# A change to a kernel

A Trainium2 kernel in Tile. Each change is traced through the code before it is run; then its result is given, and at the end why.

## The inputs

From the reference program:

~~~python
kernel_name = 'mk_xattn_ffn_d4_seqx_r8_67eef4'
~~~

The reference program's inputs, by name, type and shape:

~~~text
x: float32 [1, 1024, 128]
ctx_1024: float32 [1, 6404, 128]
mask_BxS2_bk0: bool [1, 6404]
L0_xattn_g1: float32 [128]
L0_xattn_b1: float32 [128]
L0_xattn_g2: float32 [128]
L0_xattn_b2: float32 [128]
L0_xattn_Wq: float32 [128, 1024]
L0_xattn_Wkv: float32 [128, 2048]
L0_xattn_Wout: float32 [1024, 128]
L0_ffn_gate_w: float32 [15, 128]
L0_ffn_fc1_w: float32 [15, 256, 128]
L0_ffn_fc1_b: float32 [15, 256]
L0_ffn_geglu_mult: float32 [15, 128]
L0_ffn_fc2_w: float32 [15, 128, 128]
L0_ffn_fc2_b: float32 [15, 128]
L0_ffn_s_fc1_w: float32 [512, 128]
L0_ffn_s_fc1_b: float32 [512]
L0_ffn_s_geglu_mult: float32 [256]
L0_ffn_s_fc2_w: float32 [128, 256]
L0_ffn_s_fc2_b: float32 [128]
L1_xattn_q_w: float32 [128, 128]
L1_xattn_q_b: float32 [128]
L1_xattn_k_w: float32 [128, 128]
L1_xattn_k_b: float32 [128]
L1_xattn_v_w: float32 [128, 128]
L1_xattn_v_b: float32 [128]
L1_xattn_out_w: float32 [128, 128]
L1_xattn_out_b: float32 [128]
L1_ffn_wr: float32 [128, 8]
L1_ffn_br: float32 [8]
L1_ffn_w1: float32 [8, 128, 512]
L1_ffn_b1: float32 [8, 512]
L1_ffn_w2: float32 [8, 512, 128]
L1_ffn_b2: float32 [8, 128]
L2_xattn_Wq: float32 [128, 128]
L2_xattn_Wk: float32 [128, 128]
L2_xattn_Wv: float32 [128, 128]
L2_xattn_Wo: float32 [128, 128]
L2_ffn_gate_w: float32 [512, 128]
L2_ffn_up_w: float32 [512, 128]
L2_ffn_down_w: float32 [128, 512]
L2_ffn_s_in: float32 [1]
L2_ffn_s_in_down: float32 [1]
L3_xattn_Wq: float32 [128, 128]
L3_xattn_bq: float32 [128]
L3_xattn_Wk: float32 [128, 128]
L3_xattn_bk: float32 [128]
L3_xattn_Wv: float32 [128, 128]
L3_xattn_bv: float32 [128]
L3_ffn_router_w: float32 [128, 8]
L3_ffn_w1: float32 [8, 128, 512]
L3_ffn_b1: float32 [8, 512]
L3_ffn_w2: float32 [8, 512, 128]
L3_ffn_b2: float32 [8, 128]
L3_ffn_gamma: float32 [8, 128]
L3_ffn_beta: float32 [8, 128]
~~~

## The kernel

This version passes the check below. Parts that the changes do not touch are left out, as marked.

~~~python
from contextlib import ExitStack
import numpy as np
import concourse.bass as bass
import concourse.tile as tile
from concourse import bass_isa, mybir
from concourse.bass import ds, ts
from concourse.masks import make_identity
F32 = mybir.dt.float32
F32R = mybir.dt.float32r
BF16 = mybir.dt.bfloat16
I32 = mybir.dt.int32
U8 = mybir.dt.uint8
# ... lines 13 to 15 left out
PSUM = bass.MemoryType.PSUM
P = 128
S = 1024
NT = S // P
HALF = 512
D = 128
NC = 6404
NH = 16
MASKED = -1.0e20
def chunks(n, size):
    return [(i, min(size, n - i)) for i in range(0, n, size)]
class Net:
    def __init__(self, ctx, tc, a, out):
        self.tc, self.nc, self.a, self.out = tc, tc.nc, a, out
        nc = self.nc
        self.const = ctx.enter_context(tc.tile_pool(name="const", bufs=1))
        self.small = ctx.enter_context(tc.tile_pool(name="small", bufs=3))
        self.xp = ctx.enter_context(tc.tile_pool(name="xp", bufs=1))
        self.ps_o = self.ps_s = self.ps_m = self.ps_pair = None
        self.ident = self.const.tile([P, P], F32, name="ident")
        make_identity(nc, self.ident)
        self.identb = self.const.tile([P, P], BF16, name="identb")
# ... lines 38 to 42 left out
        self.cols = self.const.tile([P, a["cols"].shape[1]], F32, name="cols")
# ... lines 44 to 46 left out
    def col(self, name, i=0, n=1):
        at = COLS[name][0] + i
        return self.cols[:, at : at + n]
    def o_tile(self):
        return self.ps_o.tile([P, 2, HALF], F32, tag="o", name="o_ps")
    def s_tile(self):
        return self.ps_s.tile([P, 2, HALF], F32, tag="s", name="s_ps")
    def m_tile(self):
        if self.ps_pair is not None:
            return self.pair_tile()[:, 0]
        return self.ps_m.tile([P, HALF], F32, tag="m", name="m_ps")
    def pair_tile(self):
        return self.ps_pair.tile([P, 2, HALF], F32, tag="pair", name="pair_ps")
    def common_banks(self, st):
        tc = self.tc
        self.ps_pair = None
        self.ps_o = st.enter_context(tc.tile_pool(name="ps_o", bufs=1, space=PSUM))
        self.ps_s = st.enter_context(tc.tile_pool(name="ps_s", bufs=2, space=PSUM))
        self.ps_m = st.enter_context(tc.tile_pool(name="ps_m", bufs=2, space=PSUM))
    def rstd(self, var, eps, n, rows=P):
# ... lines 67 to 72 left out
    def stats(self, src, n, rows=P):
        nc = self.nc
        st = self.small.tile([P, NT, 6], F32, tag="st", name="st")
# ... lines 76 to 80 left out
    def layernorm(self, dst, src, n, eps=1e-5, rows=P):
# ... lines 82 to 89 left out
    def transposed(self, src, n, rows=P):
# ... lines 91 to 96 left out
    def normed(self):
        nc = self.nc
        xn = self.xp.tile([P, NT, D], F32, tag="xn", name="xn")
        xnT = self.xp.tile([P, S], F32, tag="xnT", name="xnT")
        self.layernorm(xn, self.x, NT)
        for half in range(2):
# ... lines 103 to 107 left out
        for half in range(2):
# ... lines 109 to 117 left out
        for c0, n in chunks(NC // P * P, 4 * P):
# ... lines 119 to 129 left out
    def attn0(self):
        nc, tc, a = self.nc, self.tc, self.a
        ET = mybir.EngineType
        NK = NC + S
        DH = 64
        PAIRS = NH // 2
        HT = NT // 2
        blocks = chunks(NK, HALF)
        keys = chunks(NK, P)
        NB, NKT = len(blocks), len(keys)
        with ExitStack() as st:
            ps_o = st.enter_context(tc.tile_pool(name="a0ps_o", bufs=1, space=PSUM))
            ps_x = st.enter_context(tc.tile_pool(name="a0ps_x", bufs=2, space=PSUM))
            ps_b = st.enter_context(tc.tile_pool(name="a0ps_b", bufs=1, space=PSUM))
            self.ps_pair = None
            self.ps_m = st.enter_context(tc.tile_pool(name="a0ps_m", bufs=1, space=PSUM))
            def x_tile():
                return ps_x.tile([P, 2, HALF], F32, tag="x", name="x_ps")
            big = st.enter_context(tc.tile_pool(name="a0big", bufs=1))
            kvT = big.tile([P, NK], F32, name="kvT")
            kT = [big.tile([P, NK], F32, name=f"kT{i}") for i in range(2)]
            kTb = big.tile([P, NK], BF16, name="kTb")
# ... lines 152 to 155 left out
            mneg = big.tile([P, HT, P], F32, name="mneg")
# ... lines 157 to 161 left out
            with tc.tile_pool(name="a0raw", bufs=3) as rawp:
                lat = self.xp.tile([P, NT, D], F32, tag="xn", name="lat")
                self.layernorm(lat, self.x, NT)
                latn = self.xp.tile([P, NT, D], F32, tag="xnT", name="latn")
# ... lines 166 to 169 left out
                nc.scalar.activation(
                    kvT[:, NC:], m.rearrange("p h q -> p (h q)"), AF.Identity,
                    scale=self.col("g2"), bias=self.col("b2"),
# ... lines 173 to 209 left out
            pr = st.enter_context(tc.tile_pool(name="a0p", bufs=2))
# ... lines 211 to 213 left out
            ws, qs, qbs, mxs, rows_of, accs = {}, {}, {}, {}, {}, {}
# ... lines 215 to 241 left out
            def make_v(p, c0):
                some = keys[c0 : c0 + 4]
# ... lines 244 to 270 left out
            def max_to_rows(u):
                low = self.small.tile([P, HT, 2], F32, tag="low0", name="low0", bufs=2)
                high = self.small.tile([P, HT, 2], BF16, tag="high0", name="high0", bufs=2)
                nc.vector.tensor_reduce(low, mxs.pop(u), AX.X, ALU.max, negate=True)
                nc.vector.tensor_copy(high, low)
                parts = mneg.rearrange("p t (g r) -> p t g r", r=64)
# ... lines 277 to 304 left out
            def sums(u, c, pt):
                n = keys[c][1]
                if c < 2:
                    accs[u, c] = pr.tile([P, 2, HALF], F32, tag=f"acc{c}", name=f"acc{c}")
                on = 0 if c % 5 in (0, 2, 4) else 1
                eng = nc.gpsimd if on == 0 else nc.vector
                acc = accs[u, on]
# ... lines 312 to 315 left out
            def values(c, o, pt):
                n = keys[c][1]
                for g in range(2):
                    cols = slice(64 * g, 64 * g + 64)
                    nc.tensor.matmul(
                        o[cols], v[:n, c, cols], pt[:n, g], start=c == 0, stop=c == NKT - 1
                    )
            def finish(u, o):
                p, half = divmod(u, 2)
                ob = pr.tile([P, HALF], F32, tag="ob", name="ob", bufs=1)
# ... lines 326 to 328 left out
                for i in range(2):
                    for g in range(2):
                        cols = slice(64 * g, 64 * g + 64)
# ... lines 332 to 419 left out
    def ranks_below(self, pool, sc, n, k):
# ... lines 421 to 435 left out
        flat = "p t e f -> p (t e f)"
# ... lines 437 to 468 left out
        for half in range(2):
# ... lines 470 to 480 left out
    def ffn0(self):
        nc, tc, a = self.nc, self.tc, self.a
        E = 15
        with ExitStack() as st:
            self.common_banks(st)
            wp = st.enter_context(tc.tile_pool(name="f0w", bufs=1))
# ... lines 487 to 489 left out
            w2 = wp.tile([P, E, D], F32, name="w2")
# ... lines 491 to 504 left out
            xn, xnT = self.normed()
# ... lines 506 to 526 left out
            shared = [
# ... lines 528 to 555 left out
    def attn_softmax(self, ctxT, L, bo=None):
        nc, tc, a = self.nc, self.tc, self.a
        ET = mybir.EngineType
        blocks = chunks(NC, HALF)
        keys = chunks(NC, P)
        NB, NK = len(blocks), len(keys)
        NKP = NK * P
# ... lines 563 to 565 left out
        scale = 8.0**-0.5
        with ExitStack() as st:
            self.ps_pair = st.enter_context(tc.tile_pool(name=f"a{L}ps_m", bufs=2, space=PSUM))
            ps_x = st.enter_context(tc.tile_pool(name=f"a{L}ps_x", bufs=1, space=PSUM))
            ps_y = st.enter_context(tc.tile_pool(name=f"a{L}ps_y", bufs=1, space=PSUM))
            ps_o = st.enter_context(tc.tile_pool(name=f"a{L}ps_o", bufs=1, space=PSUM))
            dram = st.enter_context(
                tc.tile_pool(name=f"a{L}dram", bufs=1, space=bass.MemoryType.DRAM)
            )
            big = st.enter_context(tc.tile_pool(name=f"a{L}big", bufs=1))
            pr = st.enter_context(tc.tile_pool(name=f"a{L}p", bufs=2))
            kd = dram.tile([2, P, NC], F32, name="kd")
            qd = dram.tile([2, P, S], F32, name="qd")
            kS = [big.tile([P, NKP], F32R, name=f"kS{i}") for i in range(2)]
            qS = [big.tile([P, S], F32R, name=f"qS{i}") for i in range(2)]
            kb = big.tile([P, NC], BF16, name="kb")
            v = big.tile([P, NK, NH * VW + 24], F32, name="v")
            qbf = big.tile([P, S], BF16, name="qbf")
            mneg = big.tile([P, NT, P], F32, name="mneg")
            wq = big.tile([P, P], F32, name="wq")
            wk = big.tile([P, P], F32, name="wk")
            wv = big.tile([P, P], F32, name="wv")
# ... lines 588 to 614 left out
            xn, xnT = self.normed()
# ... lines 616 to 629 left out
            q32 = pr.tile([P, S], F32, tag="px", name="q32", bufs=3)
# ... lines 631 to 639 left out
            def load_parts(p):
                for g in range(2):
# ... lines 642 to 644 left out
                    for i in range(4):
# ... lines 646 to 649 left out
                        nc.sync.dma_start(
                            out=kS[p % 2][r : r + 8, :NC].bitcast(F32), in_=kd[i // 2, f]
                        )
            mxs, qzs = {}, {}
            def max_group(p, i):
                if i == 0:
                    mxs[p] = pr.tile([P, NT, NB, 2], F32, tag="mx", name="mx", bufs=2)
                    qzs[p] = pr.tile([P, S], BF16, tag="qz", name="qz")
                    nc.gpsimd.tensor_scalar_mul(qzs[p], qbf, self.col("pair", p))
                b, t = divmod(i, NT)
                at, n = blocks[b]
                m = self.pair_tile()
                for g in range(2):
                    r = slice(64 * g, 64 * g + 64)
                    nc.tensor.matmul(
                        m[:, g, :n], qzs[p][r, ts(t, P)], kb[r, at : at + n],
# ... lines 666 to 668 left out
            def max_found(p):
                nc.vector.tensor_reduce(
                    mneg.rearrange("p t (g r) -> p t g r", r=64)[:, :, :, 32],
                    mxs.pop(p).rearrange("p t b g -> p t g b"), AX.X, ALU.max, negate=True,
                )
            def max_to_rows(p):
                m = self.pair_tile()
                for t in range(NT):
                    nc.tensor.transpose(m[:, t // 4, ts(t % 4, P)], mneg[:, t], self.ident)
                q = qS[p % 2]
                nc.vector.tensor_tensor(
                    q, m.rearrange("p h q -> p (h q)"), q.bitcast(F32), ALU.add
                )
            for b0 in range(0, NB, 2):
                some = blocks[b0 : b0 + 2]
                at = some[0][0]
                n = sum(w for _, w in some)
                s = ps_x.tile([P, 2, HALF], F32, tag="x", name="x_ps")
                flat = s.rearrange("p h q -> p (h q)")
                for j, (c0, w) in enumerate(some):
                    nc.tensor.matmul(
                        s[:, j, :w], wk, ctxT[:, c0 : c0 + w], start=True, stop=True
                    )
                bk = self.col(f"L{L}_bk")
                nc.scalar.activation(kb[:, at : at + n], flat[:, :n], AF.Identity, bias=bk)
                k32 = pr.tile([P, 2 * HALF], F32, tag="px", name="k32", bufs=3)
                nc.scalar.activation(k32[:, :n], flat[:, :n], AF.Identity, bias=bk)
                kh = pr.tile([P, 2 * HALF], F32, tag="px", name="kh", bufs=3)
                nc.gpsimd.tensor_copy(kh[:, :n].bitcast(F32R), k32[:, :n])
                nc.gpsimd.tensor_tensor(k32[:, :n], k32[:, :n], kh[:, :n], ALU.subtract)
                nc.sync.dma_start(out=kd[0, :, at : at + n], in_=kh[:, :n])
                nc.sync.dma_start(out=kd[1, :, at : at + n], in_=k32[:, :n])
                for i in range(b0 * NT, (b0 + len(some)) * NT):
# ... lines 702 to 705 left out
            for c0 in range(0, NK, 8):
                some = keys[c0 : c0 + 8]
                s = ps_x.tile([P, 2, HALF], F32, tag="x", name="x_ps")
                sv = s.rearrange("p b (c d) -> p (b c) d", d=D)
                for j, (at, n) in enumerate(some):
                    nc.tensor.matmul(
                        sv[:n, j], ctxT[:, at : at + n], wv, start=True, stop=True
                    )
                full = sum(n == P for _, n in some)
                for j0, j1, n in ((0, full, P), (full, len(some), some[-1][1])):
                    if j0 < j1:
                        nc.scalar.copy(
                            v4[:n, c0 + j0 : c0 + j1, :, :8],
                            sv[:n, j0:j1].rearrange("p c (h d) -> p c h d", d=8),
                        )
            max_to_rows(0)
            per_pair = NB * NT
# ... lines 723 to 725 left out
            def more_max():
                p, i = divmod(made[0], per_pair)
# ... lines 728 to 731 left out
                if i == per_pair - 1:
                    max_found(p)
                    later.setdefault(step + 2, []).append(lambda: max_to_rows(p))
            def values(p, c, o, pts):
                n = keys[c][1]
                for j in range(4):
                    h = p + PAIRS * (j % 2)
                    nc.tensor.matmul(
                        o[32 * j : 32 * j + 32], v[:n, c, ds(VW * h, 32)], pts[j][:n],
                        start=c == 0, stop=c == NK - 1,
                    )
            def out_of_banks(o):
                ob = pr.tile([P, HALF], F32, tag="ob", name="ob")
                nc.scalar.copy(ob, o)
                dr = pr.tile([P, 16], F32, tag="dr", name="dr")
                dd = dram.tile([4, HALF], F32, tag="dd", name="dd", bufs=2)
                nc.sync.dma_start(
                    out=dd, in_=ob.rearrange("(j r) n -> j r n", r=32)[:, 8]
                )
                nc.sync.dma_start(out=dr, in_=dd.rearrange("j (a e) -> (j a) e", e=16))
                return ob, dr
            def inverted(dr):
                nc.vector.reciprocal(dr, dr)
                rr = pr.tile([4, HALF], F32, tag="rr", name="rr")
                rd = dram.tile([4, HALF], F32, tag="rd", name="rd", bufs=2)
                nc.sync.dma_start(out=rd.rearrange("j (a e) -> (j a) e", e=16), in_=dr)
                nc.sync.dma_start(out=rr, in_=rd)
                return rr
            def normalized(ob, rr):
                m = self.m_tile()
                nc.tensor.matmul(m, sel, rr, start=True, stop=True)
                nc.vector.tensor_tensor(ob, m, ob, ALU.mult)
            def projected(p, ob):
                y = self.pair_tile()
                for i in range(4):
                    for half in range(2):
                        r = slice(64 * half, 64 * half + 64)
                        nc.tensor.matmul(
                            y[:, half, ts(i, P)], ob[r, ts(i, P)], wo[r, p],
# ... lines 771 to 773 left out
                nc.vector.tensor_tensor(x, y.rearrange("p h q -> p (h q)"), x, ALU.add)
            def finish(p, o, at):
                got = {}
                def first():
                    got["ob"], got["dr"] = out_of_banks(o)
                def second():
                    got["rr"] = inverted(got["dr"])
                def third():
                    normalized(got["ob"], got["rr"])
                def fourth():
                    projected(p, got["ob"])
                first()
# ... lines 786 to 790 left out
            step = 0
            waiting = []
            accs = {}
            for _ in range(ahead):
                more_max()
            tiles = []
            for p in range(PAIRS):
                accs[p] = None
                pending = [(c, j) for c in range(NK) for j in range(4)]
                place = {}
                for c in range(NK):
                    for what in order[c % 3]:
                        if what == "M":
                            more_max()
                        elif what == "S":
                            two = (len(place) % 3) == 0
                            some = [pending.pop(0) for _ in range(2 if two else 1)]
                            n = keys[some[0][0]][1]
                            if two:
                                s = ps_x.tile([P, 2, HALF], F32, tag="x", name="x_ps")
                                pt = pr.tile([P, 2, HALF], F32, tag="px", name="px", bufs=3)
                            else:
                                s = ps_y.tile([P, 1, HALF], F32, tag="y", name="y_ps")
                                pt = pr.tile([P, 1, HALF], F32, tag="py", name="py", bufs=3)
                            for i, (c1, j) in enumerate(some):
                                half, g = divmod(j, 2)
                                r = slice(64 * g, 64 * g + KR)
                                nc.tensor.matmul(
                                    s[:, i], kS[p % 2][r, ts(c1, P)],
                                    qS[p % 2][r, ts(half, HALF)], start=True, stop=True,
                                )
                                place[c1, j] = pt[:, i]
                            nc.scalar.activation(pt[:n], s[:n], AF.Exp)
                        elif waiting:
                            pp, cc, pts = waiting.pop(0)
                            if accs[pp] is None:
                                accs[pp] = ps_o.tile([P, HALF], F32, tag="o", name="o_ps")
                            values(pp, cc, accs[pp], pts)
                            if cc == NK - 1:
                                finish(pp, accs[pp], step)
                    waiting.append((p, c, [place[c, j] for j in range(4)]))
                    if made[0] < per_pair + ahead + (step + 1) * per_pair / NK:
                        more_max()
                    for f in later.pop(step, ()):
                        f()
                    step += 1
            pp, cc, pts = waiting.pop(0)
            values(pp, cc, accs[pp], pts)
            finish(pp, accs[pp], step)
# ... lines 840 to 842 left out
        self.ps_pair = None
    def hidden(self, hp, xnT, w1, b1, e):
        nc = self.nc
        h = hp.tile([P, 4, S], F32, tag="h", name="h")
        for k in range(4):
            s = self.s_tile()
            for half in range(2):
                nc.tensor.matmul(
                    s[:, half], w1[:, ts(k, P)], xnT[:, ts(half, HALF)], start=True, stop=True
                )
            nc.scalar.activation(
                h[:, k], s.rearrange("p h q -> p (h q)"), AF.Gelu, bias=self.col(b1, 4 * e + k)
            )
        return h
    def expert_weights(self, wp, L, e):
        w1 = wp.tile([P, 512], F32, tag="w1", name="w1")
        w2 = wp.tile([P, 4, D], F32, tag="w2", name="w2")
        self.nc.sync.dma_start(out=w1, in_=self.a[f"L{L}_ffn_w1"][e])
        self.nc.scalar.dma_start(
            out=w2, in_=self.a[f"L{L}_ffn_w2"][e].rearrange("(k f) d -> f k d", f=P)
        )
        return w1, w2
    def ffn1(self):
        nc, tc, a = self.nc, self.tc, self.a
        E = 8
        with ExitStack() as st:
            self.common_banks(st)
            cp = st.enter_context(tc.tile_pool(name="f1c", bufs=1))
            wp = st.enter_context(tc.tile_pool(name="f1w", bufs=3))
            hp = st.enter_context(tc.tile_pool(name="f1h", bufs=2))
# ... lines 873 to 876 left out
            nc.sync.dma_start(out=br, in_=a["L1_ffn_br"].partition_broadcast(P))
            nc.sync.dma_start(out=b2, in_=a["L1_ffn_b2"])
            xn, xnT = self.normed()
            sc = cp.tile([P, NT, E], F32, name="sc")
            nc.vector.tensor_tensor(
                sc, self.router(xnT, wr, E), br.unsqueeze(1).to_broadcast([P, NT, E]), ALU.add
            )
            cw = self.ranks_below(cp, sc, E, 1)
            cT = self.weights_transposed(cp, cw, E)
            self.add_projected(cT, b2)
            for e in range(E):
                w1, w2 = self.expert_weights(wp, 1, e)
                h = self.hidden(hp, xnT, w1, "L1_b1", e)
                for half in range(2):
                    y = self.m_tile()
                    for i in range(4):
                        for k in range(4):
                            nc.tensor.matmul(
                                y[:, ts(i, P)], h[:, k, ts(4 * half + i, P)], w2[:, k],
                                start=k == 0, stop=k == 3,
                            )
# ... lines 898 to 915 stand in the diff
            for t, name in ((wq, "wq"), (wk, "wk"), (wv, "wv"), (wo, "wo")):
# ... lines 917 to 1033 stand in the diff
        nc.vector.tensor_reduce(m, w, AX.X, ALU.max, apply_absolute_value=True)
        gs = sp.tile([P, 1], F32, name=name + "s")
        nc.gpsimd.partition_all_reduce(gs, m, P, bass_isa.ReduceOp.max)
        nc.vector.reciprocal(gs, gs)
        nc.vector.tensor_scalar_mul(gs, gs, 448.0 * 6.0)
        return gs
    def inverse(self, sp, gs, name):
        r = sp.tile([P, 1], F32, name=name)
        self.nc.vector.reciprocal(r, gs)
        return r
    def quantize(self, qp, w, n, gs, igs):
        nc = self.nc
        nb = n // 16
        wb = w.rearrange("p (b s) -> p b s", s=16)
        def sm(tag):
            return qp.tile([P, 64], F32, tag=tag, name=tag)[:, :nb]
        sc, dq, tmp, c = sm("sc"), sm("dq"), sm("tmp"), sm("c")
        nc.vector.tensor_reduce(sc, wb, AX.X, ALU.max, apply_absolute_value=True)
        nc.vector.tensor_scalar(sc, sc, 1.0 / 6.0, gs, ALU.mult, ALU.mult)
        nc.vector.tensor_scalar(sc, sc, 448.0, 0.0, ALU.min, ALU.max)
        nc.vector.tensor_single_scalar(
            c.bitcast(I32), sc.bitcast(I32), 0x7F800000, ALU.bitwise_and
        )
        nc.vector.tensor_scalar(c, c, 2.0**-6, 1.5 * 2.0**20, ALU.max, ALU.mult)
        nc.vector.tensor_tensor(tmp, sc, c, ALU.add)
        nc.vector.tensor_tensor(tmp, tmp, c, ALU.subtract)
        nc.vector.tensor_scalar(dq, tmp, igs, None, ALU.mult)
        nc.vector.scalar_tensor_tensor(tmp, dq, 0.0, dq, ALU.is_equal, ALU.add)
        nc.vector.reciprocal(tmp, tmp)
        big = [qp.tile([P, S], F32, tag=f"q{i}", name=f"q{i}")[:, :n] for i in range(2)]
        mag, t = big
        nc.vector.tensor_tensor(
            mag.rearrange("p (b s) -> p b s", s=16), wb,
            tmp.unsqueeze(2).to_broadcast([P, nb, 16]), ALU.mult,
# ... lines 1068 to 1071 left out
        nc.vector.tensor_scalar(t, mag, 5.0, 2.0, ALU.is_ge, ALU.mult)
        nc.vector.scalar_tensor_tensor(t, mag, 3.5, t, ALU.is_ge, ALU.add)
        nc.vector.scalar_tensor_tensor(t, mag, 2.5, t, ALU.is_ge, ALU.add)
        nc.vector.tensor_scalar_mul(t, t, 2.0)
        for mid in (1.75, 1.25, 0.75, 0.25):
            nc.vector.scalar_tensor_tensor(t, mag, mid, t, ALU.is_ge, ALU.add)
        nc.vector.tensor_scalar_mul(dq, dq, 0.5)
        tb = t.rearrange("p (b s) -> p b s", s=16)
        nc.vector.tensor_tensor(tb, tb, dq.unsqueeze(2).to_broadcast([P, nb, 16]), ALU.mult)
# ... lines 1081 to 1084 left out
    def ffn2(self):
        nc, tc, a = self.nc, self.tc, self.a
        FF = 512
        with ExitStack() as st:
            self.common_banks(st)
            sp = st.enter_context(tc.tile_pool(name="f2s", bufs=1))
            qp = st.enter_context(tc.tile_pool(name="f2q", bufs=2))
            hp = st.enter_context(tc.tile_pool(name="f2h", bufs=2))
# ... lines 1093 to 1106 left out
            nc.vector.reciprocal(isin, sin)
            wT = {}
            for name, w in raw.items():
                flat = w.rearrange("p k d -> p (k d)")
                gs = self.global_scale(sp, flat, name + "m")
                self.quantize(qp, flat, FF, gs, self.inverse(sp, gs, name + "i"))
                wT[name] = sp.tile([P, FF], F32, name=name + "T")
# ... lines 1114 to 1116 left out
            self.quantize(qp, xn.rearrange("p t d -> p (t d)"), S, sin[:, 0:1], isin[:, 0:1])
            xqT = self.xp.tile([P, S], F32, tag="xnT", name="xqT")
            for half in range(2):
                m = self.transposed(xn[:, 4 * half : 4 * half + 4], 4)
                nc.vector.tensor_copy(xqT[:, ts(half, HALF)], m)
            for t2 in range(NT // 2):
                h = hp.tile([P, 2, FF], F32, tag="h", name="h")
                for i in range(2):
                    t = 2 * t2 + i
                    s = self.s_tile()
                    for k, name in enumerate(("gate", "up")):
                        nc.tensor.matmul(
                            s[:, k], xqT[:, ts(t, P)], wT[name], start=True, stop=True
# ... lines 1130 to 1132 left out
                    nc.vector.tensor_tensor(h[:, i], s[:, 1], g, ALU.mult)
                self.quantize(qp, h.rearrange("p i f -> p (i f)"), S, sin[:, 1:2], isin[:, 1:2])
                for i in range(2):
                    t = 2 * t2 + i
                    hT = hp.tile([P, FF], F32, tag="hT", name="hT")
                    nc.scalar.copy(
                        hT, self.transposed(h[:, i].rearrange("p (k d) -> p k d", d=P), 4)
                    )
                    y = self.m_tile()
                    for k in range(4):
                        nc.tensor.matmul(
                            y[:, :D], hT[:, ts(k, P)], wT["down"][:, ts(k, P)],
                            start=k == 0, stop=k == 3,
                        )
                    nc.vector.tensor_tensor(self.x[:, t], y[:, :D], self.x[:, t], ALU.add)
    def ffn3(self):
        nc, tc, a = self.nc, self.tc, self.a
        E = 8
        with ExitStack() as st:
            self.common_banks(st)
            cp = st.enter_context(tc.tile_pool(name="f3c", bufs=1))
            wp = st.enter_context(tc.tile_pool(name="f3w", bufs=3))
            hp = st.enter_context(tc.tile_pool(name="f3h", bufs=2))
# ... lines 1156 to 1163 left out
            xn, xnT = self.normed()
            lg = cp.tile([P, NT, E], F32, name="lg")
            nc.vector.tensor_copy(lg, self.router(xnT, wr, E))
            sel = self.ranks_below(cp, lg, E, 2)
            cw = self.exp_shifted(cp, lg, E, "cw")
            nc.vector.tensor_tensor(cw, cw, sel, ALU.mult)
# ... lines 1170 to 1172 left out
            for e in range(E):
                w1, w2 = self.expert_weights(wp, 3, e)
                h = self.hidden(hp, xnT, w1, "L3_b1", e)
                res = hp.tile([P, NT, D], F32, tag="res", name="res")
                for half in range(2):
                    y = self.m_tile()
                    for i in range(4):
                        yt = y[:, ts(i, P)]
                        for k in range(4):
                            nc.tensor.matmul(
                                yt, h[:, k, ts(4 * half + i, P)], w2[:, k], start=k == 0, stop=False
                            )
                        nc.tensor.matmul(yt, self.ones[:1, :], b2[:, e], start=False, stop=True)
                    tt = slice(4 * half, 4 * half + 4)
                    nc.vector.tensor_tensor(
                        res[:, tt], y.rearrange("p (t d) -> p t d", d=D), xn[:, tt], ALU.add
# ... lines 1189 to 1192 left out
                nc.vector.tensor_tensor(rg, r, cw[:, :, e], ALU.mult)
                for t in range(NT):
                    nc.vector.tensor_scalar(
                        res[:, t], res[:, t], mv[:, t, 0:1], rg[:, t : t + 1],
                        ALU.subtract, ALU.mult,
                    )
                nc.vector.tensor_tensor(
                    res, res, gam[:, e : e + 1].to_broadcast([P, NT, D]), ALU.mult
                )
                nc.vector.tensor_tensor(self.x, self.x, res, ALU.add)
    def run(self, stages):
# ... lines 1204 to 1208 left out
        with ExitStack() as st:
            cp = st.enter_context(tc.tile_pool(name="ctxp", bufs=1))
            if stages & {2, 4, 6}:
                ctxT = cp.tile([P, NC], F32, name="ctxT")
                with tc.tile_pool(name="ctxraw", bufs=3) as rawp, ExitStack() as banks:
                    self.common_banks(banks)
                    def keep(raw, c0, n, rows):
                        m = self.transposed(raw, n, rows)
                        nc.scalar.copy(ctxT[:, c0 : c0 + n * rows], m[:, : n * rows])
                    self.load_context(rawp, keep)
            if 2 in stages:
                self.attn_softmax(ctxT, 1, a["L1_bo"])
            if 3 in stages:
                self.ffn1()
            if 4 in stages:
                self.attn_heads(ctxT)
            if 5 in stages:
                self.ffn2()
            if 6 in stages:
                self.attn_softmax(ctxT, 3)
        if 7 in stages:
            self.ffn3()
        nc.sync.dma_start(out=self.out.rearrange("(t p) d -> p t d", p=P), in_=self.x)
COLS = {}
def _columns(inputs):
    i = inputs
    parts = {
        "g1": i["L0_xattn_g1"][:, None], "b1": i["L0_xattn_b1"][:, None],
        "g2": i["L0_xattn_g2"][:, None], "b2": i["L0_xattn_b2"][:, None],
        "L0_b1": i["L0_ffn_fc1_b"].reshape(30, P).T,
        "L0_mult": i["L0_ffn_geglu_mult"].T,
        "L0_sb1": i["L0_ffn_s_fc1_b"].reshape(4, P).T,
        "L0_smult": i["L0_ffn_s_geglu_mult"].reshape(2, P).T,
        "L1_bq": i["L1_xattn_q_b"][:, None], "L1_bk": i["L1_xattn_k_b"][:, None],
        "L1_bv": i["L1_xattn_v_b"][:, None],
        "L1_b1": i["L1_ffn_b1"].reshape(32, P).T,
        "L3_bq": i["L3_xattn_bq"][:, None], "L3_bk": i["L3_xattn_bk"][:, None],
# ... lines 1246 to 1263 stand in the diff
    for h in range(NH):
        g, p = divmod(h, NH // 2)
        for half in range(2):
            r = 64 * half + 32 * g
            out[r : r + 8, p] = w[8 * h : 8 * h + 8]
    return out
def arrays(inputs):
    i = {k: np.asarray(v) for k, v in inputs.items()}
    parts = lambda w: np.ascontiguousarray(w.transpose(0, 2, 1))
    den = np.repeat(np.eye(4, dtype=np.float32), 32, axis=1)
    out = {
        "x": i["x"][0], "ctx": i["ctx_1024"][0], "mask": i["mask_BxS2_bk0"],
        "cols": _columns(i), "den_rows": den,
        "L0_gateT": i["L0_ffn_gate_w"].T,
        "L0_w1T": i["L0_ffn_fc1_w"].transpose(2, 0, 1),
        "L0_w2T": i["L0_ffn_fc2_w"].transpose(2, 0, 1),
        "L0_s1T": i["L0_ffn_s_fc1_w"].T, "L0_s2T": i["L0_ffn_s_fc2_w"].T,
        "L0_b2": np.concatenate([i["L0_ffn_fc2_b"], i["L0_ffn_s_fc2_b"][None]]),
# ... lines 1282 to 1288 stand in the diff
        "L3_wo": _out_rows(np.eye(P, dtype=np.float32)),
    }
    for name in (
        "L0_xattn_Wq", "L0_xattn_Wkv", "L0_xattn_Wout", "L1_ffn_wr", "L1_ffn_br", "L1_ffn_w1",
        "L1_ffn_w2", "L1_ffn_b2", "L2_ffn_gate_w", "L2_ffn_up_w", "L2_ffn_down_w", "L2_ffn_s_in",
        "L2_ffn_s_in_down", "L3_ffn_router_w", "L3_ffn_w1", "L3_ffn_w2", "L3_ffn_b2",
        "L3_ffn_gamma", "L3_ffn_beta",
    ):
        out[name] = i[name]
    return {k: np.ascontiguousarray(v) for k, v in out.items()}
def program(nc, ins, stages=frozenset(range(8))):
    aps = {
        k: nc.dram_tensor(f"in_{k}", v.shape, mybir.dt.from_np(v.dtype), kind="ExternalInput").ap()
        for k, v in ins.items()
    }
    out = nc.dram_tensor("out_x", (S, D), F32, kind="ExternalOutput").ap()
    with tile.TileContext(nc) as tc, ExitStack() as ctx:
        Net(ctx, tc, aps, out).run(set(stages))
def kernel(**inputs):
    import concourse.bacc as bacc
    from concourse.bass_utils import run_bass_kernel_spmd
# ... lines 1310 to 1313 left out
    return r.results[0]["out_x"].reshape(1, S, D)
~~~

## The check

Each version is built for the chip and then run in the instruction-level simulator with its race detector on. The run must end, and the outputs must be finite and agree with the reference within bounds. A version can fail by a data race, a semaphore race, a deadlock, NaN or inf, wrong values, a read of memory that it has not written, or a refusal by the build. The simulator fills memory that was never written with NaN and refuses most reads of bytes that still belong to an earlier tile. Tile gives a tile its slot at its first write; tiles of one tag take their slots in the order in which the code first writes them, while other ready work may be reordered; a deadlock over slots is found when the kernel is built. The race detector takes semaphore waits and drains, with what follows from them, as order. Queue order serves between TensorE's matmuls and transposes, except in the row-tile case below; on another engine it does not order a compute instruction's write after an earlier compute instruction's read, whatever the distance. It also counts as data races, when nothing orders them, two engines on one PSUM bank and 32-partition quadrant, reads included; two matmuls from different row tiles of one tiling mode into one bank and quadrant; and two Pool instructions in which different Q7 cores both read or both write the same 16 partitions, the cores being counted from each operand's start partition. A wait on an engine's compute instruction covers its earlier compute instructions. Most reads of SBUF or PSUM bytes last written under another tensor's name are refused, padding included.

## Change 1, to the kernel above

~~~diff
--- before.py
+++ after.py
@@ -898,18 +898,30 @@
                     self.add_weighted(y, half, cw, e)
     def attn_heads(self, ctxT):
         nc, tc, a = self.nc, self.tc, self.a
+        ET = mybir.EngineType
         keys = chunks(NC, P)
+        blocks = chunks(NC, HALF)
+        NB, NK = len(blocks), len(keys)
+        K = NH // 2
         scale = 8.0**-0.5
         with ExitStack() as st:
-            self.common_banks(st)
+            self.ps_pair = st.enter_context(tc.tile_pool(name="a2ps_m", bufs=1, space=PSUM))
+            ps_x = st.enter_context(tc.tile_pool(name="a2ps_x", bufs=2, space=PSUM))
+            ps_o = st.enter_context(tc.tile_pool(name="a2ps_o", bufs=1, space=PSUM))
+            dram = st.enter_context(
+                tc.tile_pool(name="a2dram", bufs=1, space=bass.MemoryType.DRAM)
+            )
             big = st.enter_context(tc.tile_pool(name="a2big", bufs=1))
             pr = st.enter_context(tc.tile_pool(name="a2p", bufs=2))
-            kT = big.tile([P, NC], F32, name="kT")
-            kTb = big.tile([P, NC], BF16, name="kTb")
-            qz = big.tile([P, 4, S], F32, name="qz")
+            kd = dram.tile([2, P, NC], F32, name="kd2")
+            kst = dram.tile([4, P, NC], F32, name="kst")
+            qd = dram.tile([2, P, S], F32, name="qd2")
+            qst = dram.tile([4, P, S], F32, name="qst")
+            kb = big.tile([P, NC], BF16, name="kb2")
             qn = big.tile([P, 4, S], BF16, name="qn")
+            qS = big.tile([P, 4, S], F32R, name="qS2")
             vz = [big.tile([P, 4 * 136], F32, name=f"vz{i}") for i in range(2)]
-            wq = big.tile([P, 4, P], F32, name="wq")
+            wq = big.tile([P, D], F32, name="wq")
             wk = big.tile([P, D], F32, name="wk")
             wv = big.tile([P, D], F32, name="wv")
             wo = big.tile([P, D], F32, name="wo")
@@ -917,117 +929,193 @@
                 nc.sync.dma_start(out=t, in_=a[f"L2_{name}"])
             for t in vz:
                 nc.gpsimd.memset(t, 0.0)
+            st.enter_context(
+                tc.manual_schedule(engines={ET.PE, ET.Activation, ET.DVE, ET.Pool})
+            )
+            def e_tile():
+                return pr.tile([P, NH, HALF], F32, tag="e", name="e")
+            def stacked(dst, src, first, at, n):
+                for j in range(4):
+                    d = dst[j, :, at : at + n].rearrange("(g i d) n -> g i d n", g=4, i=4)
+                    for i in range(4):
+                        s = src[first(i), :, at : at + n].rearrange(
+                            "(g j d) n -> g j d n", g=4, j=4
+                        )
+                        nc.sync.dma_start(out=d[:, i], in_=s[:, j])
+            def parts(x32, to, at, n):
+                high = e_tile().rearrange("p h q -> p (h q)")[:, :n]
+                nc.gpsimd.tensor_copy(high.bitcast(F32R), x32)
+                nc.gpsimd.tensor_tensor(x32, x32, high, ALU.subtract)
+                nc.sync.dma_start(out=to[0, :, at : at + n], in_=high)
+                nc.sync.dma_start(out=to[1, :, at : at + n], in_=x32)
+            for b0 in range(0, NB, 4):
+                some = blocks[b0 : b0 + 4]
+                start = some[0][0]
+                n = sum(w for _, w in some)
+                k32 = e_tile().rearrange("p h q -> p (h q)")[:, :n]
+                for j0 in range(0, len(some), 2):
+                    two = some[j0 : j0 + 2]
+                    at = two[0][0]
+                    w2 = sum(w for _, w in two)
+                    s = ps_x.tile([P, 2, HALF], F32, tag="x", name="x_ps")
+                    flat = s.rearrange("p h q -> p (h q)")
+                    for i, (c0, w) in enumerate(two):
+                        nc.tensor.matmul(
+                            s[:, i, :w], wk, ctxT[:, c0 : c0 + w], start=True, stop=True
+                        )
+                    nc.scalar.copy(kb[:, at : at + w2], flat[:, :w2])
+                    nc.scalar.copy(k32[:, at - start : at - start + w2], flat[:, :w2])
+                parts(k32, kd, start, n)
+                stacked(kst, kd, lambda i: i // 2, start, n)
             xn, xnT = self.normed()
+            s = ps_x.tile([P, 2, HALF], F32, tag="x", name="x_ps")
+            for half in range(2):
+                nc.tensor.matmul(s[:, half], wq, xnT[:, ts(half, HALF)], start=True, stop=True)
+            q32 = e_tile().rearrange("p h q -> p (h q)")[:, :S]
+            nc.scalar.activation(q32, s.rearrange("p h q -> p (h q)"), AF.Copy, scale=scale)
             for j in range(4):
-                for half in range(2):
-                    m = self.m_tile()
-                    nc.tensor.matmul(m, wq[:, j], xnT[:, ts(half, HALF)], start=True, stop=True)
-                    nc.vector.tensor_scalar_mul(qz[:, j, ts(half, HALF)], m, scale)
-                    nc.gpsimd.tensor_scalar_mul(
-                        qn[:, j, ts(half, HALF)], qz[:, j, ts(half, HALF)], -1.0
-                    )
-            for at, n in chunks(NC, HALF):
-                m = self.m_tile()
-                nc.tensor.matmul(m[:, :n], wk, ctxT[:, at : at + n], start=True, stop=True)
-                nc.vector.tensor_copy(kT[:, at : at + n], m[:, :n])
-                nc.gpsimd.tensor_copy(kTb[:, at : at + n], kT[:, at : at + n])
-            o = self.o_tile()
+                nc.gpsimd.tensor_scalar_mul(qn[:, j], q32, self.col("quad", j))
+            parts(q32, qd, 0, S)
+            stacked(qst, qd, lambda i: i % 2, 0, S)
+            nc.sync.dma_start(out=qS.bitcast(F32), in_=qst.rearrange("j p n -> p j n"))
             steps = [(c, at, n, half) for c, (at, n) in enumerate(keys) for half in range(2)]
-            def rows(i):
-                g = i % 4
-                return i // 4, g, slice(32 * g, 32 * g + 32)
-            def least_part(step, k, low):
-                c, at, n, half = step
-                s = self.s_tile()
-                for i in range(2):
-                    j, g, r = rows(2 * k + i)
-                    nc.tensor.matmul(
-                        s[:n, i], kTb[r, at : at + n], qn[r, j, ts(half, HALF)],
-                        start=True, stop=True,
-                    )
-                if k == 0:
-                    nc.vector.tensor_copy(low[:n], s[:n])
-                else:
-                    nc.vector.tensor_tensor(low[:n], s[:n], low[:n], ALU.min)
-            def exp_part(step, k, mneg, e):
-                c, at, n, half = step
-                s = self.s_tile()
-                for i in range(2):
-                    j, g, r = rows(2 * k + i)
-                    nc.tensor.matmul(
-                        s[:n, i], kT[r, at : at + n], qz[r, j, ts(half, HALF)],
-                        start=True, stop=False,
-                    )
-                for i in range(2):
-                    nc.tensor.matmul(
-                        s[:n, i], self.identb[:, :n], mneg, start=False, stop=True
-                    )
-                nc.scalar.activation(e[:n, 2 * k : 2 * k + 2], s[:n], AF.Exp)
-            def least(step, low):
-                n = step[2]
-                mneg = pr.tile([P, HALF], BF16, tag="mneg", name="mneg")
-                if n < P:
-                    nc.vector.memset(mneg, 0.0)
-                nc.vector.tensor_tensor(mneg[:n], low[:n, 0], low[:n, 1], ALU.min)
-                return mneg
-            def share(step, e):
-                n = step[2]
-                t = pr.tile([P, 8, HALF], F32, tag="t", name="t", bufs=1)
-                nc.vector.tensor_tensor(t[:n], e[:n, :8], e[:n, 8:], ALU.add)
-                nc.vector.tensor_tensor(t[:n, :4], t[:n, :4], t[:n, 4:], ALU.add)
-                nc.vector.tensor_tensor(t[:n, :2], t[:n, :2], t[:n, 2:4], ALU.add)
-                nc.vector.tensor_tensor(t[:n, 0], t[:n, 0], t[:n, 1], ALU.add)
-                nc.vector.reciprocal(t[:n, 1], t[:n, 0])
-                for k in range(4):
-                    es = e[:n, 4 * k : 4 * k + 4]
-                    nc.vector.tensor_tensor(
-                        es, es, t[:n, 1:2].to_broadcast([n, 4, HALF]), ALU.mult
-                    )
-            def make_values(c, at, n):
-                z = vz[c % 2]
-                m = self.m_tile()
-                nc.tensor.matmul(m[:n, :D], ctxT[:, at : at + n], wv, start=True, stop=True)
-                dst = z.rearrange("p (j x) -> p j x", x=136)[:n, :, :P]
+            N = len(steps)
+            o = ps_o.tile([P, 2, HALF], F32, tag="o", name="o_ps")
+            lows, mnegs, es, accs, sums, invs, kts = {}, {}, {}, {}, {}, {}, {}
+            def load_keys(c):
+                at, n = keys[c]
+                kts[c] = pr.tile([P, 4, P], F32R, tag="kS", name="kS", bufs=3)
+                nc.sync.dma_start(
+                    out=kts[c][:, :, :n].bitcast(F32),
+                    in_=kst[:, :, at : at + n].rearrange("j p n -> p j n"),
+                )
+            def make_values(c):
+                at, n = keys[c]
+                m = self.pair_tile()
+                nc.tensor.matmul(m[:n, 0, :D], ctxT[:, at : at + n], wv, start=True, stop=True)
+                dst = vz[c % 2].rearrange("p (j x) -> p j x", x=136)[:n, :, :P]
                 dst = dst.rearrange("p j (g y) -> p j g y", y=32)[:, :, :, :8]
-                src = m[:n, :D].rearrange("p (g j d) -> p j g d", g=4, j=4)
+                src = m[:n, 0, :D].rearrange("p (g j d) -> p j g d", g=4, j=4)
                 for j in range(4):
                     nc.vector.tensor_copy(dst[:, j], src[:, j])
-            def values(step, e):
-                c, at, n, half = step
-                if half == 0:
-                    make_values(c, at, n)
-                z = vz[c % 2]
-                for i in range(NH):
-                    j, g, r = rows(i)
+            def heads(k):
+                return [(k // 2, slice(32 * g, 32 * g + 32)) for g in (2 * (k % 2), 2 * (k % 2) + 1)]
+            def least_made(slot):
+                i, k = divmod(slot, K)
+                c, at, n, half = steps[i]
+                m = self.pair_tile()
+                for t, (j, r) in enumerate(heads(k)):
                     nc.tensor.matmul(
-                        o[r, half], z[:n, ds(P * j + 32 * g, 32)], e[:n, i],
-                        start=c == 0 and j == 0, stop=c == len(keys) - 1 and j == 3,
-                    )
-            def new_low():
-                return pr.tile([P, 2, HALF], F32, tag="low", name="low")
-            low = new_low()
-            for k in range(8):
-                least_part(steps[0], k, low)
-            mneg = least(steps[0], low)
-            done = None
-            for i, step in enumerate(steps):
-                after = steps[i + 1] if i + 1 < len(steps) else None
-                e = pr.tile([P, NH, HALF], F32, tag="e", name="e")
-                low = new_low() if after else None
-                for k in range(8):
-                    exp_part(step, k, mneg, e)
-                    if after:
-                        least_part(after, k, low)
-                if after:
-                    mneg = least(after, low)
-                share(step, e)
-                if done:
-                    values(*done)
-                done = (step, e)
-            values(*done)
-            ob = pr.tile([P, 2, HALF], F32, tag="ob", name="ob", bufs=1)
+                        m[:n, t], kb[r, at : at + n], qn[r, j, ts(half, HALF)],
+                        start=True, stop=True,
+                    )
+                if k == 0:
+                    lows[i] = pr.tile([P, 2, HALF], BF16, tag="low", name="low")
+                    t = lows[i]
+                else:
+                    t = pr.tile([P, 2, HALF], BF16, tag="lb", name="lb", bufs=3)
+                nc.scalar.copy(t[:n], m[:n])
+                return t
+            def least_so_far(slot, t):
+                i, k = divmod(slot, K)
+                n = steps[i][2]
+                low = lows[i]
+                if k:
+                    nc.vector.tensor_tensor(low[:n], t[:n], low[:n], ALU.min)
+                if k == K - 1:
+                    mnegs[i] = pr.tile([P, HALF], BF16, tag="mneg", name="mneg")
+                    nc.vector.tensor_tensor(mnegs[i][:n], low[:n, 0], low[:n, 1], ALU.min)
+            def exps(slot):
+                i, k = divmod(slot, K)
+                c, at, n, half = steps[i]
+                if k == 0:
+                    es[i] = e_tile()
+                s = ps_x.tile([P, 2, HALF], F32, tag="x", name="x_ps")
+                for t, (j, r) in enumerate(heads(k)):
+                    nc.tensor.matmul(
+                        s[:, t], kts[c][r, j], qS[r, j, ts(half, HALF)], start=True, stop=False
+                    )
+                for t in range(2):
+                    nc.tensor.matmul(
+                        s[:, t], self.identb[:n], mnegs[i][:n], start=False, stop=True
+                    )
+                nc.scalar.activation(es[i][:n, 2 * k : 2 * k + 2], s[:n], AF.Exp)
+            def summed(slot):
+                i, k = divmod(slot, K)
+                n = steps[i][2]
+                if k == 0:
+                    return
+                e = es[i][:n, 2 * k : 2 * k + 2]
+                if k == 1:
+                    accs[i] = pr.tile([P, 2, HALF], F32, tag="acc", name="acc")
+                    nc.vector.tensor_tensor(accs[i][:n], es[i][:n, 0:2], e, ALU.add)
+                else:
+                    nc.vector.tensor_tensor(accs[i][:n], accs[i][:n], e, ALU.add)
+                if k == K - 1:
+                    sums[i] = pr.tile([P, HALF], F32, tag="sum", name="sum")
+                    nc.vector.tensor_tensor(
+                        sums[i][:n], accs[i][:n, 0], accs[i][:n, 1], ALU.add
+                    )
+            def inverted(i):
+                n = steps[i][2]
+                t = sums[i]
+                nc.scalar.activation(t[:n], t[:n], AF.Ln)
+                invs[i] = pr.tile([P, HALF], F32, tag="inv", name="inv")
+                nc.scalar.activation(invs[i][:n], t[:n], AF.Exp, scale=-1.0)
+            def shared(i, k, eng):
+                n = steps[i][2]
+                e = es[i][:n, 2 * k : 2 * k + 2]
+                r = invs[i][:n].unsqueeze(1).to_broadcast([n, 2, HALF])
+                eng.tensor_tensor(e, e, r, ALU.mult)
+            def values(i, j, part):
+                c, at, n, half = steps[i]
+                for g in range(4):
+                    cols = ts(part, HALF // 2)
+                    nc.tensor.matmul(
+                        o[32 * g : 32 * g + 32, half, cols], vz[c % 2][:n, ds(P * j + 32 * g, 32)],
+                        es[i][:n, 4 * j + g, cols],
+                        start=c == 0 and j == 0 and part == 0,
+                        stop=c == NK - 1 and j == 3 and part == 1,
+                    )
+            AHEAD = K + 2
+            VALUES = K + 6
+            SLOTS = N * K
+            kept = {}
+            for c in range(2):
+                load_keys(c)
+            for slot in range(AHEAD):
+                least_so_far(slot, least_made(slot))
+            for slot in range(SLOTS + 3 * K):
+                i, k = divmod(slot, K)
+                if k == 0 and slot < SLOTS:
+                    c, half = steps[i][0], steps[i][3]
+                    if half == 0 and c + 2 < NK:
+                        load_keys(c + 2)
+                if slot + AHEAD < SLOTS:
+                    kept[slot + AHEAD] = least_made(slot + AHEAD)
+                if slot < SLOTS:
+                    exps(slot)
+                at = slot - VALUES
+                if 0 <= at < SLOTS:
+                    if at % (2 * K) == 0:
+                        make_values(steps[at // K][0])
+                    values(at // K, at % K // 2, at % 2)
+                if 0 < slot <= SLOTS:
+                    summed(slot - 1)
+                if slot - 1 + AHEAD in kept:
+                    least_so_far(slot - 1 + AHEAD, kept.pop(slot - 1 + AHEAD))
+                if 1 <= i <= N:
+                    if k == 1:
+                        inverted(i - 1)
+                    elif k == 2:
+                        for p in range(K - 1):
+                            shared(i - 1, p, nc.gpsimd)
+                    elif k == 3:
+                        shared(i - 1, K - 1, nc.vector)
+            ob = e_tile()[:, :2]
             nc.vector.tensor_copy(ob, o)
             self.add_projected(ob.rearrange("p h q -> p (h q)"), wo)
+        self.ps_pair = None
     def global_scale(self, sp, w, name):
         nc = self.nc
         m = sp.tile([P, 1], F32, name=name)
@@ -1246,18 +1334,13 @@
         "L3_bv": i["L3_xattn_bv"][:, None],
         "L3_b1": i["L3_ffn_b1"].reshape(32, P).T,
         "pair": np.tile(np.repeat(np.eye(8, dtype=np.float32), 8, axis=0), (2, 1)),
+        "quad": -np.tile(np.repeat(np.eye(4, dtype=np.float32), 8, axis=0), (4, 1)),
     }
     at = 0
     for name, p in parts.items():
         COLS[name] = (at, p.shape[1])
         at += p.shape[1]
     return np.concatenate(list(parts.values()), 1)
-def _by_group(w):
-    w = np.asarray(w)
-    out = np.zeros((w.shape[1], P, 4), w.dtype)
-    for h in range(NH):
-        out[:, 8 * h : 8 * h + 8, h % 4] = w[8 * h : 8 * h + 8].T
-    return out
 def _out_rows(w):
     w = np.asarray(w)
     out = np.zeros((P, NH // 2, w.shape[1]), w.dtype)
@@ -1282,7 +1365,7 @@
         "L1_wq": i["L1_xattn_q_w"].T, "L1_wk": i["L1_xattn_k_w"].T,
         "L1_wv": i["L1_xattn_v_w"].T, "L1_won": i["L1_xattn_out_w"].T,
         "L1_wo": _out_rows(i["L1_xattn_out_w"].T), "L1_bo": i["L1_xattn_out_b"],
-        "L2_wq": parts(_by_group(i["L2_xattn_Wq"])), "L2_wk": i["L2_xattn_Wk"].T,
+        "L2_wq": i["L2_xattn_Wq"].T, "L2_wk": i["L2_xattn_Wk"].T,
         "L2_wv": i["L2_xattn_Wv"].T, "L2_wo": i["L2_xattn_Wo"].T,
         "L3_wq": i["L3_xattn_Wq"].T, "L3_wk": i["L3_xattn_Wk"].T,
         "L3_wv": i["L3_xattn_Wv"].T, "L3_won": np.eye(P, dtype=np.float32),
~~~

### Trace

1. Hunks in order.
- First hunk, `attn_heads`: PSUM pools become `a2ps_m` (tag `pair`, 1 buf), `a2ps_x` (tag `x`, 2), `a2ps_o` (tag `o`, 1). New DRAM tiles are `kd2`, `kst`, `qd2`, `qst`; new SBUF tiles are `kb2`, `qS2`; `wq` becomes [P, D].
- Second hunk: a manual schedule on PE, ACT, DVE, Pool. K and Q are split into high and low parts and restacked through DRAM. Tag `e` doubles as scratch. New tags are `kS` (3), `low`, `lb` (3), `mneg`, `acc`, `sum`, `inv`. A slot pipeline replaces the step loop.
- Third hunk: column `quad` added, `_by_group` removed.
- Fourth hunk: `L2_wq` becomes a plain transpose.

2. PSUM count. `pair` takes 2 banks, `x` 2×2 = 4, `o` 2: 8 in all, the full set. `m_tile` returns `self.pair_tile()[:, 0]` since `ps_pair` is set, so the stale `ps_m` is unused. `run` closes `ctxraw`'s banks before the stages. The count fits.

3. SBUF per partition, in bytes. `ctxT` 25616; `kb2` 12808; `qn` 8192; `qS2` 16384; `vz` 4352; weights 2048; `e` 2×32768 = 65536; `kS` 6144; `low` 4096; `lb` 6144; `mneg` 2048; `acc` 8192; `sum` 4096; `inv` 4096. The sum is 169752, about 166 KiB. The old version also held `kT` 25616 and `t` 16384, so the new total is smaller.

4. Shapes. NC = 6404 = 50×128 + 4, so NK = 51 and the last key chunk is (6400, 4). `blocks` has 13 entries, the last (6144, 260). For b0 = 12, `some` has one block, n = 260, w2 = 260, and `flat[:, :260]` reads what `s[:, 0, :260]` wrote. `kd` and `kst` are covered over 0..6404. N = 102, SLOTS = 816.

5. Tag `e` in the prologue. Each trip writes `k32`, then `high`: two live tiles, two slots. The next `k32` waits until one of the two slots is free, and the DMAs of both tiles depend only on earlier Pool work. Four trips give 8 tiles, then come `q32` and its `high`. The `qn` products stand before `parts(q32, ...)` on Pool, and Tile tracks the read before the subtract. No cycle forms.

6. Does the stacking give the right scores? `kst[j]` rows (g, i, d) take `kd[i // 2]` rows (g, j, d): high, high, low, low. `qst` takes `i % 2`: high, low, high, low. The 32-row contraction sums all four cross products for head 4g + j. In `values`, `es[..., 4*j+g]` matches `heads(k)`: index 2k+t gives j = k//2, g = 2(k%2)+t. The indices agree. `quad` is −1 on rows of member j in each group of 32, so `qn[:, j]` is the masked, negated q.

7. Row tiles. `heads(k)` gives two different 32-row groups, written to `m[:n, 0]` and `m[:n, 1]`, which are separate banks; the same holds for `s[:, t]`. The identity matmul then adds into both banks; for n = 128 it uses the full array, a different tiling mode. For n = 4 `identb[:4]` uses row group 0, while `s[:, 1]` was just written from rows 32.. or 96.., and `s[:, 0]` from rows 64.. for odd k. That is a possible row-tile conflict, only at c = 50 and after the score matmul of step 8.

8. Who writes the bytes of `kts[c]` that `exps` reads? The only writer is `out=kts[c][:, :, :n].bitcast(F32)`. The reader is `kts[c][r, j]`, with no column slice, so all 128 columns are the stationary operand. For c = 0, 25 and 49, n = 128 and the tile is wholly written. For c = 50, n = 4: columns 0..3 of each j are written, columns 4..127 are not. No memset of `kS` appears in the diff. The old code read `kT[r, at : at + n]`, sliced to n. `attn_softmax` reads a padded `kS` of NKP columns, but whatever fills that padding lies in lines left out and concerns another tile.

9. Following it. With three slots, `kts[50]` is loaded at step i = 96 (c = 48, half 0, slot 768) and takes the freed slot, that of `kts[47]`, last read at slot 767. Bytes 4..127 of each j still belong to `kts[47]`. At slot 800 (i = 100, k = 0) the matmul reads `kts[50][0:32, 0]`, 128 columns. The simulator refuses this matmul's read of bytes still belonging to an earlier tile. The garbage would reach only output partitions 4..127, which `s[:n]` never reads, but the refusal is on the read itself. This holds on every schedule.

10. Is an earlier deadlock possible in the pipeline? Tag `e`: `es[i+2]` is first written at slot 8(i+2) = 8i+16 and needs the slot of `es[i]`. `values` for step i run at slots 8i+14 .. 8i+21. So `values(i, ...)` at 8i+16..8i+21 stand after the Exp of slot 8i+16 in program order, and that Exp needs `es[i]` released. A cycle must be tested.

11. ACT at slot 8i+16: the `least_made` copy, then the Exp into `es[i+2]`, which blocks until all `values(i)` finish on PE. PE in code order: slot 8i+16 least matmuls, exps matmuls into an `x` slot (free), `values` part 2 of 8. Slot 8i+17: the least matmuls need the single `pair` slot, whose reader, the ACT copy of slot 8i+16, precedes the blocked Exp, so it is freed. Exps go into the second `x` slot, then values part 3. Slot 8i+18: the least matmuls need `pair`, held by slot 8i+17's tile, whose ACT copy stands behind the blocked Exp. The exps of this slot also need a third `x` slot, and both are held for Exp reads. `values` parts 4..7 stand behind these on PE.

12. Can reordering break the cycle? Freely scheduled, PE could run `values` parts 4..7 early: they need `shared(i)`, issued at slots 8i+10 and 8i+11, and `vz`, both already done. But `tc.manual_schedule(engines={ET.PE, ET.Activation, ...})` covers this loop. Read by its name, it keeps code order on PE and ACT. Then for i = 0 the cycle closes: Exp of slot 16 waits on `es[0]`'s release, which waits on `values(0, 2, 0)` at slot 18, queued behind matmuls that wait on ACT. `VALUES = K + 6` = 14 plus 8 parts exceeds the 16-slot reuse distance, and `a2p` has `bufs=2` with no override in `e_tile`.

13. Remaining places, briefly. In `values`, `start` is set only on part 0, per quadrant; part 1 at j = 0 finds its bits cleared and overwrites, which is right. `vz[c % 2]` is rewritten two chunks later, in order. `mnegs[i]` is written at slot 8i−2, before `exps` at 8i. The `sum`, `inv` and `acc` lifetimes stay under two steps. Exp and `mneg` rows are sliced to n.

14. Weighing. Two faults were found. The slot cycle on tag `e` among PE and ACT arises at slots 16 to 18 and, being a deadlock over slots, would be found at build, ahead of any run; it rests on the manual schedule holding code order. Should the order be loose, the unsliced read of `kts[50]` at slot 800 would be refused. A pass is unlikely either way, and the forecast is the deadlock.

Verdict before the run: it deadlocks (chance of passing: 3 in 100).

### Result

The version deadlocked.

~~~text
DeadlockException: Deadlock detected!
Tile kS_28544 (needed by I-28545, InstDMACopy from kernel.py::988) is waiting for a slot of tag 'kS' (without tag= or offset=, a tile's tag is its name) of pool 'a2p' (bufs=3); all of that tag's slots are held by kS_27933, kS_27995, kS_28234.
Tile e_28241 (needed by I-28247, InstActivation from kernel.py::1042) is waiting for a slot of tag 'e' (without tag= or offset=, a tile's tag is its name) of pool 'a2p' (bufs=2); all of that tag's slots are held by e_28002, e_28106.
Tile pair_ps_28275 (needed by I-28276, InstMatmult from kernel.py::1008) is waiting for a slot of tag 'pair' of pool 'a2ps_m' (bufs=1); all of that tag's slots are held by pair_ps_28256.
If the tiles on a line above must be live at the same time, raise bufs= for their tag or give some of them another tag.
  line 1395, in kernel: program(nc, ins)
  line 1388, in program: with tile.TileContext(nc) as tc, ExitStack() as ctx:
~~~

## Trying a fix

Steps 10 to 12 found it. Line 1042's Exp needs `e_28241`; `e_28002` and `e_28106` are `es[0]` and `es[1]`. Line 1008 needs `pair_ps_28275`, held by slot 17's `pair_ps_28256`; `kS_28544` merely queues behind. `values(i)` must finish by slot 8i+15. Steps 7 and 8 need mending too.

~~~diff
--- before.py
+++ after.py
@@ -986,4 +986,6 @@
                 at, n = keys[c]
                 kts[c] = pr.tile([P, 4, P], F32R, tag="kS", name="kS", bufs=3)
+                if n < P:
+                    nc.vector.memset(kts[c].bitcast(F32), 0.0)
                 nc.sync.dma_start(
                     out=kts[c][:, :, :n].bitcast(F32),
@@ -1025,4 +1027,6 @@
                 if k == K - 1:
                     mnegs[i] = pr.tile([P, HALF], BF16, tag="mneg", name="mneg")
+                    if n < P:
+                        nc.vector.memset(mnegs[i], 0.0)
                     nc.vector.tensor_tensor(mnegs[i][:n], low[:n, 0], low[:n, 1], ALU.min)
             def exps(slot):
@@ -1038,5 +1042,5 @@
                 for t in range(2):
                     nc.tensor.matmul(
-                        s[:, t], self.identb[:n], mnegs[i][:n], start=False, stop=True
+                        s[:, t], self.identb, mnegs[i], start=False, stop=True
                     )
                 nc.scalar.activation(es[i][:n, 2 * k : 2 * k + 2], s[:n], AF.Exp)
@@ -1079,5 +1083,5 @@
                     )
             AHEAD = K + 2
-            VALUES = K + 6
+            VALUES = K + 4
             SLOTS = N * K
             kept = {}
@@ -1097,8 +1101,9 @@
                     exps(slot)
                 at = slot - VALUES
-                if 0 <= at < SLOTS:
+                if 0 <= at < SLOTS and at % K < 4:
                     if at % (2 * K) == 0:
                         make_values(steps[at // K][0])
-                    values(at // K, at % K // 2, at % 2)
+                    for part in range(2):
+                        values(at // K, at % K, part)
                 if 0 < slot <= SLOTS:
                     summed(slot - 1)
~~~

`values(i)` now fills slots 8i+12 to 8i+15, after `shared` at 8i+10 and 8i+11 and before the Exp at 8i+16, so `e` frees in code order. Zeroed `kS` padding and a full-row identity matmul over zeroed `mneg` rows cover the four-key chunk. No tile is added. The `kS` memset waits only for slot 767's matmuls. Left over are hidden faults, accuracy through Ln and the split scores, and the unseen `add_projected`. Chance of passing: 77 in 100.

The patched version passed the check.

The run confirms that the three edits together pass the check; it proves neither the `kS` padding nor the `mneg` edit alone, and the patched version was not run on a chip. The patch cures the fault. It gives up spreading `values` over eight slots: four slots now take two calls each. The cause's "must finish by slot 8i+15" is too strict: step 11 blocks TensorE only at slot 8i+18, so slot 8i+17 would do.

## Why change 1 failed

The rule comes from the message: tiles of one tag that are live together need as many slots as there are tiles. Under a kept code order, the last reader of a tile must also not queue behind work that waits for the blocked writer or for something queued after it on its engine.

In the kernel before change 1, `values(*done)` for a step was issued one trip later, before the trip that reuses its `e` slot.

The Trainium skill, "PSUM — Partial Sum Buffer", states that ScalarE's queue is strict FIFO and that matmuls run in program order.

On a chip. The build stops while the instructions are being ordered, so no program exists and nothing reaches a chip.

The trace in hindsight. Steps 10 and 11 decided it and hold. Two slips stand beside them: step 1 calls the tags `low` and `mneg` new, though the kernel before change 1 had both, and step 9 writes "Bytes 4..127" where it is columns 4..127 of each j. Step 12 rested on a guess from the name `manual_schedule`; the deadlock fits code order being kept on TensorE and ScalarE. The message omits the `x` wait of step 11, likely because TensorE stops earlier at `pair`.

The unsliced read `kts[c][r, j]` at c = 50 (steps 8 and 9) and the row-tile doubt of step 7 were never run by themselves, because the build stopped first. The patched version has neither: it clears `kts[c]` under `if n < P` before the load, and it uses the full `self.identb` with a zeroed `mnegs[i]`.

To carry over. When a loop becomes a slot pipeline under a manual schedule, compare two slots for each tag: the last read of tile i and the first write of tile i + bufs. If the read comes later, follow each engine's queue in code order to see whether the reader stands behind an instruction that waits for the blocked write, or for something queued after it on the writer's engine. A wait for work queued before the blocked write, such as the `pair` wait at slot 8i+17, does no harm.
